# A change to a kernel

A Trainium2 kernel in raw Bass. Each change is traced through the code before it is run; then its result is given, and at the end why.

## The inputs

From the reference program:

~~~python
kernel_name = 'mk_macaron_d1_jaxref_r8_44e826'
~~~

The reference program's inputs, by name, type and shape:

~~~text
L0_attn_x: float32 [1, 2048, 128]
L0_attn_Wq: float32 [128, 128]
L0_attn_bq: float32 [128]
L0_attn_Wk: float32 [128, 128]
L0_attn_bk: float32 [128]
L0_attn_Wv: float32 [128, 128]
L0_attn_bv: float32 [128]
L0_attn_Wo: float32 [128, 128]
L0_attn_bo: float32 [128]
L0_ffn_ln1_w: float32 [128]
L0_ffn_ln2_w: float32 [128]
L0_ffn_wq: float32 [128, 128]
L0_ffn_wk: float32 [128, 64]
L0_ffn_wv: float32 [128, 64]
L0_ffn_wo: float32 [128, 128]
L0_ffn_router_w: float32 [128, 8]
L0_ffn_w_gate: float32 [8, 128, 448]
L0_ffn_w_up: float32 [8, 128, 448]
L0_ffn_w_down: float32 [8, 448, 128]
~~~

## The kernel

This version passes the check below. Parts that the changes do not touch are left out, as marked.

~~~python
import numpy as np
import concourse.bass as bass
from concourse import mybir
F32 = mybir.dt.float32
BF16 = mybir.dt.bfloat16
I32 = mybir.dt.int32
ALU = mybir.AluOpType
ACT = mybir.ActivationFunctionType
AX = mybir.AxisListType
T, D = 2048, 128
TT = T // 128
H, HD = 16, 8
HPG = 4
NG = H // HPG
CH = 512
NC = T // CH
TPC = CH // 128
KROWS = 96
GUARD = 9 * HD
E, M = 8, 448
MC, MR = 4, 112
# ... lines 22 to 27 stand in the diff
TOPK = 2
NSLOT = (TOPK * T + E * 127) // 128
ROW = D + 2
SB, MB = 3, 3
PB = 3
MD = 4
XR, OR = 8, 4
def core_schedule():
    chunks = []
# ... lines 37 to 39 left out
    for j, (g, c) in enumerate(chunks):
# ... lines 41 to 44 left out
            units += [(j, qt, h, some, c) for h in range(0, HPG, some)]
        todo += [("rowmax",) + u + (k == len(units) - 1,) for k, u in enumerate(units)]
    steps = [(j, kt) for j, (g, c) in enumerate(chunks) for kt in range(TPC * (c + 1))]
    events = []
    hop = 190.0
# ... lines 50 to 57 stand in the diff
        bank = turn % MB
        limit = max(limit, pe)
        if split_due and (max(split_due[0][1], banks[bank]) <= limit or
                          forced and (done == len(todo) or todo[done][1] > until)):
            j, at = split_due.pop(0)
            pe = max(pe, banks[bank], at) + 220
            dve = max(dve, pe + hop) + 1000
# ... lines 65 to 76 stand in the diff
            _, j, qt, h, some, kc, final = todo[done]
            g, c = chunks[j]
            if not forced and (banks[bank] > limit or j > now + MD - 1 or operands[g] > limit):
                return False
            width = min(CH, (TPC * c + qt + 1) * 128 - kc * CH) * some
            pe = max(pe, banks[bank], operands[g]) + width / 2.4 + 3 + (56 * some if kc == c else 0)
# ... lines 83 to 98 left out
    for s in range(len(steps) + 1):
# ... lines 100 to 115 left out
        if s:
            pj, pk = steps[s - 1]
            n = CH - max(0, pk - TPC * chunks[pj][1]) * 128
            main(exp_at[HPG * s - 1] + hop, 4 * n / 2.4 + 60, min(j, len(chunks) - 1))
            values_at[s - 1] = pe
            events.append(("values", s - 1, pj, pk))
# ... lines 122 to 129 stand in the diff
        return nc.alloc_sbuf_tensor(name, shape, dt)
    xs = sb("xs", [128, TT, D])
    x1 = sb("x1", [128, TT, D])
    hT = sb("hT", [128, T])
    qa = sb("qa", [128, 2, HPG, T], BF16)
    ka = sb("ka", [128, 2, HPG, T], BF16)
# ... lines 136 to 138 left out
    onat = sb("onat", [128, TT, D])
    arena = sb("arena", [128, 11 * CH])
    hn = onat
    def tmp(n):
        return arena[:, n * CH:(n + 1) * CH]
    otf = sb("otf", [128, 2, CH])
    rec = sb("rec", [128, 2, CH])
# ... lines 146 to 152 stand in the diff
    wus = sb("wus", [128, E, M])
    wds = sb("wds", [128, E, MC, D])
    pay = arena[:, 0:TOPK * TT * ROW].rearrange("p (k t c) -> p k t c", k=TOPK, c=ROW)
    xr0 = TOPK * TT * ROW
    xring = arena[:, xr0:xr0 + XR * ROW].rearrange("p (b c) -> p b c", b=XR)
    xt = hT[:, 0:2 * 128].rearrange("p (b t) -> p b t", b=2)
    obuf = hT[:, 256:256 + OR * D].rearrange("p (b d) -> p b d", b=OR)
    padrow = sb("padrow", [128, ROW])
    rowid = sb("rowid", [128, TOPK, TT], I32)
    below = sb("below", [128, 128])
    ones = sb("ones", [128, 128])
    kstep = sb("kstep", [128, TT])
    jstep = sb("jstep", [128, NSLOT])
    before = sb("before", [128, E, E])
    inti = sb("inti", [128, NSLOT + TT], I32)
    rw = sb("rw", [128, NSLOT * E])
    cnt = sb("cnt", [128, 4, E])
    posf = sb("posf", [128, TOPK, TT])
    posi = sb("posi", [128, TOPK, TT], I32)
    etf = sb("etf", [128, NSLOT])
    eti = sb("eti", [128, NSLOT], I32)
    identf = sb("identf", [128, 128])
# ... lines 175 to 178 left out
    rev = sb("rev", [128, E])
    stats = sb("stats", [128, TT, 6])
    mv = sb("mv", [128, TT, 2])
    rst = sb("rst", [128, 4, TT])
# ... lines 183 to 187 left out
    gw = rec[:, :, :].rearrange("p a (b t e) -> p (a b) t e", t=TT, e=E)
    gs = sb("gs", [128, 6, TT])
    ps = nc.alloc_psum_tensor("ps", [128, 8, CH], F32)
    pflat = probs[:, :, :, :].rearrange("p a h t -> p (a h t)")
    sgb = [pflat[:, i * CH:i * CH + M] for i in (0, 1)]
    acb = [pflat[:, i * CH:i * CH + M] for i in (2, 3)]
    atb = [pflat[0:MR, i * CH:(i + 1) * CH].rearrange("p (c t) -> p c t", c=MC) for i in (4, 5)]
    qsplit = nc.dram_tensor("qsplit", [3, 128, T], BF16, kind="Internal").ap()
    ksplit = nc.dram_tensor("ksplit", [5, 128, T], BF16, kind="Internal").ap()
# ... lines 197 to 202 stand in the diff
        sems.append(s)
        return s
    load_s = sem("load_s")
    const_s = sem("const_s")
    dve_s = sem("dve_s")
    pool_s = sem("pool_s")
# ... lines 209 to 226 left out
    first_s = [sem(f"first{c}_s") for c in range(NC)]
    ld_s = [sem(f"ld{g}_s") for g in range(NG)]
# ... lines 229 to 231 left out
    mm_s = sem("mm_s")
    mfree_s = sem("mfree_s")
    mx_s = sem("mx_s")
    m3_s = sem("m3_s")
    mrow_s = [sem(f"mrow{k}_s") for k in range(MD)]
    gd_s = [sem(f"gd{k}_s") for k in range(MD)]
    otf_s = sem("otf_s")
# ... lines 239 to 247 stand in the diff
    sd2_s = sem("sd2_s")
    h2_s = sem("h2_s")
    h2p_s = sem("h2p_s")
    h2t_s = sem("h2t_s")
    lg_s = sem("lg_s")
    mxl_s = sem("mxl_s")
    ex_s = sem("ex_s")
    rk_s = sem("rk_s")
    rank_s = sem("rank_s")
# ... lines 257 to 270 left out
    fin_s = [sem(f"fin{k}_s") for k in range(TOPK)]
# ... lines 272 to 275 left out
    chunks, events, _ = core_schedule()
# ... lines 277 to 284 left out
    def load_operands(sp, g, cols, done):
        b, heads, rows = g % 2, slice(g * HPG, (g + 1) * HPG), 3 * HD
        for r in range(3):
            for src, at, dst in ((qsplit, 0, qa), (ksplit, r * HD, ka)):
                sp.dma_start(dst[r * rows:(r + 1) * rows, b, :, cols],
                             src.rearrange("l (i h) t -> (l i) h t", h=H)[at:at + rows, heads, cols]
# ... lines 291 to 308 stand in the diff
            pool.iota(revi[:, :], pattern=[[-1, E]], base=E, channel_multiplier=0).then_inc(pool_s, 1)
            pool.iota(inti[:, 0:NSLOT], pattern=[[1, NSLOT]], base=0, channel_multiplier=0).then_inc(pool_s, 1)
            pool.iota(inti[:, NSLOT:], pattern=[[128, TT]], base=0, channel_multiplier=0).then_inc(pool_s, 1)
            pool.iota(rowid[:, :, :], pattern=[[T, TOPK], [128, TT]], base=0, channel_multiplier=1).then_inc(pool_s, 1)
            pool.memset(padrow[:, :], 0.0).then_inc(pool_s, 1)
            pool.memset(below[:, :], 0.0).then_inc(pool_s, 1)
            pool.memset(ones[:, :], 1.0).then_inc(pool_s, 1)
            pool.memset(before[:, :, :], 0.0).then_inc(pool_s, 1)
            pool.wait_ge(pool_s, n + 8)
            pool.iota(padrow[:, D + 1:D + 2].bitcast(I32), pattern=[[0, 1]], base=TOPK * T,
                      channel_multiplier=1).then_inc(const_s, 1)
            pool.affine_select(out=below[:, :], in_=below[:, :], compare_op=ALU.is_ge, fill=1.0,
                               base=0, pattern=[[-1, 128]], channel_multiplier=1).then_inc(const_s, 1)
            pool.affine_select(out=before[:, :, :], in_=before[:, :, :], compare_op=ALU.is_ge, fill=1.0,
                               base=0, pattern=[[-1, E], [1, E]], channel_multiplier=0).then_inc(const_s, 1)
            pool.tensor_copy(jstep[:, :], inti[:, 0:NSLOT]).then_inc(const_s, 1)
            pool.tensor_copy(kstep[:, :], inti[:, NSLOT:]).then_inc(const_s, 1)
            for tile in (identf, identb):
                pool.affine_select(out=tile[:, :], in_=tile[:, :], compare_op=ALU.not_equal, fill=1.0,
                                   base=0, pattern=[[-1, 128]], channel_multiplier=1).then_inc(const_s, 1)
            pool.affine_select(out=mask_rows[:, :], in_=mask_rows[:, :], compare_op=ALU.is_ge, fill=MASKED,
                               base=0, pattern=[[-1, 128]], channel_multiplier=1).then_inc(const_s, 1)
            pool.affine_select(out=mask_cols[:, :], in_=mask_cols[:, :], compare_op=ALU.is_ge, fill=MASKED,
                               base=0, pattern=[[1, 128]], channel_multiplier=-1).then_inc(const_s, 1)
            pool.tensor_copy(rev[:, :], revi[:, :]).then_inc(const_s, 1)
            pool.wait_ge(const_s, 10)
# ... lines 335 to 341 stand in the diff
        with nc.Block() as block:
            @block.sync
            def _(sp):
                one = bass.ds(layer, 1)
                sp.dma_start(w5s[:, :, :], w5[one].rearrange("o p w d -> (o p) w d")).then_inc(par_s, 16)
                sp.dma_start(b4s[:, :], b4[one].rearrange("o p w -> (o p) w")).then_inc(par_s, 16)
                sp.dma_start(vbc[:, :, :].rearrange("p v d -> p (v d)"),
                             vecs[one].broadcast_to([128, 4 * D])).then_inc(par_s, 16)
                sp.dma_start(wos[:, :], wo_w[one].rearrange("o p d -> (o p) d")).then_inc(par_s, 16)
# ... lines 351 to 369 left out
                for ev in events:
                    if ev[0] == "maxout":
# ... lines 372 to 376 left out
                        sp.dma_start(guard[j % MD].rearrange("l r t -> r l t"), m3[:, j % MD, :, :]).then_inc(gd_s[j % MD], 16)
                        sp.wait_ge(gd_s[j % MD], 16 * (j // MD + 1))
                        sp.dma_start(qa[GUARD:GUARD + 3, g % 2, :, c * CH:(c + 1) * CH],
                                     guard[j % MD].rearrange("l (h q) t -> l h (q t)", h=HPG)).then_inc(mrow_s[j % MD], 16)
                    elif ev[0] == "reload" and ev[1] + 2 < NG:
# ... lines 382 to 387 stand in the diff
                sp.wait_ge(reset_s, 16)
            @block.vector
            def _(dve):
                n = [0]
                def link(ins):
                    n[0] += 1
                    ins.then_inc(dve_s, 1)
                    dve.wait_ge(dve_s, n[0])
# ... lines 396 to 401 left out
                dve.tensor_scalar(rst[:, 0, :], mv[:, :, 1], LN_EPS, None, ALU.add).then_inc(var_s, 1)
# ... lines 403 to 412 left out
                dve.tensor_scalar(rst[:, 1, :], rst[:, 1, :], 1.0 / D, RMS_EPS, ALU.mult, ALU.add).then_inc(var_s, 1)
                dve.wait_ge(std_s, 2)
                link(dve.reciprocal(rst[:, 1, :], rst[:, 1, :]))
                with dve.If(layer == 1):
                    dve.memset(rst[:, 3, :], 1.0).then_inc(dve_s, 1)
                with dve.If(layer != 1):
                    dve.tensor_copy(rst[:, 3, :], rst[:, 1, :]).then_inc(dve_s, 1)
                n[0] += 1
                dve.wait_ge(dve_s, n[0])
                dve.wait_ge(par_s, 80)
                def norms(c):
# ... lines 424 to 427 left out
                    for t in range(TPC * c, TPC * (c + 1)):
                        dve.scalar_tensor_tensor(hn[:, t, :], x1[:, t, :], rst[:, 3, t:t + 1], vbc[:, V_LN1, :],
                                                 ALU.mult, ALU.mult).then_inc(hn_s, 1)
                norms(0)
                norms(1)
                def remainder(i):
                    dve.wait_ge(y0_s, i + 1)
                    dve.tensor_tensor(tmp(6 + i % 2), tmp(4 + i % 2), parts(i)[:, 0, :], ALU.subtract).then_inc(r_s, 1)
                for c in range(NC):
                    cols = slice(c * CH, (c + 1) * CH)
                    for which in (0, 1):
# ... lines 439 to 441 left out
                        for k in (0, 1):
                            dve.wait_ge(proj_s, 2 * i + k + 1)
                            dve.scalar_tensor_tensor(tmp(2 * (i % 2) + k), ps[:, 2 + 2 * which + k, :],
                                                     b4s[:, 2 * which + k:2 * which + k + 1], rtab[:, k, cols],
                                                     ALU.add, ALU.mult).then_inc(rope_s, 1)
# ... lines 447 to 453 left out
                    dve.tensor_tensor(vv[:, TPC * c:TPC * (c + 1), :, 0:HD],
                                      ps[:, 6 + c % 2, :].rearrange("p (t h d) -> p t h d", t=TPC, h=H),
                                      vbc[:, V_BV:V_BV + 1, :].rearrange("p o (h d) -> p o h d", h=H).broadcast_to(
                                          [128, TPC, H, HD]), ALU.add).then_inc(vv_s, 1)
                dve.wait_ge(y2_s, 2 * NC - 2)
                remainder(2 * NC - 1)
                dve.wait_ge(y_s, 2 * NC)
                dve.wait_ge(vv_s, NC)
                dve.memset(ps[:, 6:8, :], 0.0).then_inc(ot0_s, 1)
                mi = 0
                n = [0]
                def link(ins):
                    n[0] += 1
                    ins.then_inc(dvb_s, 1)
# ... lines 468 to 474 stand in the diff
                    if kind == "rowmax":
                        _, j, qt, h0, some, kc, final = ev
                        g, c = chunks[j]
                        w = min(CH, (TPC * c + qt + 1) * 128 - kc * CH)
                        dve.tensor_reduce(mpart[:, j % MD, h0:h0 + some, qt, kc],
                                          ps[:, bank, 0:some * w].rearrange("p (h w) -> p h w", h=some),
                                          axis=AX.X, op=ALU.max).then_inc(mfree_s, 1)
                        if final:
                            dve.wait_ge(mfree_s, mi)
# ... lines 484 to 487 left out
                    elif kind == "maxout":
# ... lines 489 to 491 left out
                        src = ps[0:16, bank, 0:128]
                        link(dve.tensor_copy(m3[:, j % MD, 0, :], src))
                        dve.tensor_tensor(mr, src, m3[:, j % MD, 0, :], ALU.subtract).then_inc(mfree_s, 1)
                        dve.wait_ge(mfree_s, mi)
                        link(dve.tensor_copy(m3[:, j % MD, 1, :], mr))
                        dve.tensor_tensor(m3[:, j % MD, 2, :], mr, m3[:, j % MD, 1, :],
                                          ALU.subtract).then_inc(m3_s, 1)
                    elif kind == "normalise":
                        j = ev[1]
                        g, c = chunks[j]
                        turned = ps[:, bank, :].rearrange("p (q h r) -> p q h r", q=TPC, r=32)
                        link(dve.reciprocal(rden[:, :, :, :], turned[:, :, :, HD:HD + 1]))
                        dve.tensor_tensor(
                            onat[:, TPC * c:TPC * (c + 1), 32 * g:32 * g + 32].rearrange("p q (h i) -> p q h i", i=HD),
                            turned[:, :, :, 0:HD], rden[:, :, :, :].broadcast_to([128, TPC, HPG, HD]),
# ... lines 507 to 512 stand in the diff
                    pool.memset(guard_rows(b), 0.0).then_inc(zero_s, 1)
                pool.wait_ge(zero_s, 2)
                def third(i):
                    pool.wait_ge(y1_s, i + 1)
                    pool.tensor_tensor(parts(i)[:, 2, :], tmp(6 + i % 2), parts(i)[:, 1, :],
                                       ALU.subtract).then_inc(y2_s, 1)
                for i in range(2 * NC):
# ... lines 520 to 522 left out
                    pool.tensor_tensor(tmp(4 + i % 2), tmp(2 * (i % 2)), tmp(2 * (i % 2) + 1),
                                       ALU.add).then_inc(y_s, 1)
# ... lines 525 to 527 left out
                pool.wait_ge(y2_s, 2 * NC)
                for ev in events:
                    if ev[0] == "reload" and ev[1] + 2 < NG:
                        pool.wait_ge(scores_s, group_end(ev[1]))
                        pool.memset(guard_rows(ev[1] % 2), 0.0).then_inc(zero_s, 1)
                        pool.wait_ge(zero_s, ev[1] + 3)
            @block.scalar
            def _(act):
                act.wait_ge(var_s, 1)
                act.activation(rst[:, 0, :], rst[:, 0, :], ACT.Sqrt).then_inc(std_s, 1)
                act.wait_ge(var_s, 2)
                act.activation(rst[:, 1, :], rst[:, 1, :], ACT.Sqrt).then_inc(std_s, 1)
                def second(i):
                    act.wait_ge(r_s, i + 1)
                    act.activation(parts(i)[:, 1, :], tmp(6 + i % 2), ACT.Copy).then_inc(y1_s, 1)
                def turned(c):
                    act.wait_ge(htp_s, c + 1)
                    act.activation(hT[:, c * CH:(c + 1) * CH], ps[:, c % 2, :], ACT.Copy).then_inc(ht_s, 1)
                turned(0)
                for c in range(NC):
                    if c + 1 < NC:
                        turned(c + 1)
                    for i in (2 * c, 2 * c + 1):
# ... lines 551 to 553 left out
                        act.activation(parts(i)[:, 0, :], tmp(4 + i % 2), ACT.Copy).then_inc(y0_s, 1)
# ... lines 555 to 557 left out
                for ev in events:
                    if ev[0] == "scores":
                        _, s, j, kt, h = ev
# ... lines 561 to 568 left out
                    elif ev[0] == "evacuate":
                        j = ev[1]
                        act.wait_ge(pv_s, sum(TPC * (c + 1) for _, c in chunks[:j + 1]))
                        if j >= 2:
                            act.wait_ge(otn_s, j - 1)
                        act.activation(otf[:, j % 2, :], ps[:, 6 + j % 2, :], ACT.Copy).then_inc(otf_s, 1)
            @block.tensor
            def _(pe):
# ... lines 577 to 585 left out
                for c in range(NC):
# ... lines 587 to 597 left out
                    for k in range(TPC):
                        t = TPC * c + k
                        ins = pe.matmul(ps[:, 6 + c % 2, k * 128:(k + 1) * 128], hT[:, t * 128:(t + 1) * 128],
                                        w5s[:, W_V, :], start=True, stop=True)
                    ins.then_inc(vp_s, 1)
                pe.wait_ge(rope_s, 4 * NC)
                pe.wait_ge(vv_s, NC)
                mi = 0
# ... lines 606 to 612 stand in the diff
                        mi += 1
                    if kind == "rowmax":
                        _, j, qt, h0, some, kc, final = ev
                        g, c = chunks[j]
# ... lines 617 to 622 left out
                        for k in range(some):
                            dst = ps[:, bank, k * n:(k + 1) * n]
# ... lines 625 to 629 left out
                        ins.then_inc(mm_s, 1)
                    elif kind == "maxout":
                        j = ev[1]
                        pe.wait_ge(mx_s, j + 1)
                        pe.transpose(ps[0:16, bank, 0:128], mx[:, j % MD, :], identf[:, :]).then_inc(mm_s, 1)
                    elif kind == "normalise":
                        j = ev[1]
                        pe.wait_ge(otf_s, j + 1)
# ... lines 638 to 643 stand in the diff
                        g, c = chunks[j]
                        b = g % 2
                        if kt == 0 and h == 0:
                            pe.wait_ge(mrow_s[j % MD], 16 * (j // MD + 1))
                        q0 = max(0, kt - TPC * c) * 128
                        n = CH - q0
# ... lines 650 to 653 left out
                        dst = ps[:, u % SB, 0:n]
# ... lines 655 to 660 left out
                    elif kind == "values":
                        _, s, j, kt = ev
# ... lines 663 to 667 left out
                        for h in range(HPG):
                            ins = pe.matmul(ps[32 * h:32 * h + HD + 1, 6 + j % 2, q0:CH],
                                            vv[:, kt, g * HPG + h, :], probs[:, s % 2, h, 0:CH - q0],
                                            start=kt == 0, stop=kt == TPC * (c + 1) - 1)
                        ins.then_inc(pv_s, 1)
# ... lines 673 to 822 stand in the diff
                with pool.If(layer != 1):
                    for k in range(TOPK):
                        for t in range(TT):
                            pool.indirect_dma_start(sent, bass.IndirectOffsetOnAxis(ap=posi[:, k, t:t + 1], axis=0),
                                                    pay[:, k, t, :], None).then_inc(sent_s, 16)
# ... lines 828 to 834 left out
                    pool.wait_ge(sent_s, 16 * TOPK * TT)
                    for k in range(OR):
                        pool.wait_ge(res_s[k], 16 * len(range(k, NSLOT, OR)))
                    pool.dma_reset(swdge_sems)
            @block.sync
            def _(sp):
                with sp.If(layer != 1):
                    sp.wait_ge(sent_s, 16 * TOPK * TT)
# ... lines 843 to 847 left out
                    for k in range(OR):
                        sp.wait_ge(res_s[k], 16 * len(range(k, NSLOT, OR)))
# ... lines 850 to 854 left out
            def _(pe):
                def turn(u):
# ... lines 857 to 859 left out
                    pe.transpose(ps[:, 7, 0:128], xring[:, u % XR, 0:D], identf[:, :]).then_inc(xtp_s, 1)
# ... lines 861 to 896 left out
            def _(act):
                def copy_turned(u):
# ... lines 899 to 901 left out
                    act.activation(xt[:, u % 2, :], ps[:, 7, 0:128], ACT.Copy).then_inc(xt_s, 1)
                with act.If(layer != 1):
                    copy_turned(0)
                    for i in range(NSLOT + 1):
                        if i + 1 < NSLOT:
                            copy_turned(i + 1)
                        if i < NSLOT:
# ... lines 909 to 911 left out
                            act.activation(sgb[i % 2], ps[:, 2 * (i % 2), 0:M], ACT.Silu).then_inc(sg_s, 1)
                        if i:
# ... lines 914 to 917 left out
                            act.activation(atb[u % 2], ps[0:MR, 4 + u % 2, :].rearrange("p (c t) -> p c t", c=MC),
                                           ACT.Copy).then_inc(at_s, 1)
            @block.vector
            def _(dve):
                with dve.If(layer != 1):
                    for i in range(NSLOT + 2):
                        if i < NSLOT:
# ... lines 925 to 929 left out
                            dve.scalar_tensor_tensor(acb[i % 2], sgb[i % 2], xring[:, i % XR, D:D + 1],
                                                     ps[:, 2 * (i % 2) + 1, 0:M], ALU.mult, ALU.mult).then_inc(ac_s, 1)
                        if i >= 2:
# ... lines 933 to 936 left out
                            dve.tensor_copy(obuf[:, u % OR, :], ps[:, 6, 0:D]).then_inc(ob_s, 1)
                    flat = x1[:, :, :].rearrange("p t d -> p (t d)")
                    for k in range(TOPK):
                        dve.wait_ge(fin_s[k], 16)
                        dve.tensor_tensor(flat, flat, arena[:, k * T:(k + 1) * T], ALU.add).then_inc(end_s, 1)
                        dve.wait_ge(end_s, k + 1)
                    dve.scalar_tensor_tensor(xs[:, :, :].rearrange("p t d -> p (t d)"), flat, 0.5,
                                             xs[:, :, :].rearrange("p t d -> p (t d)"),
                                             ALU.mult, ALU.add).then_inc(end_s, 1)
        nc.all_engine_barrier(sems_to_clear=all_sems)
    with nc.Block() as block:
        @block.sync
        def _(sp):
            sp.dma_start(out.rearrange("(t p) d -> p t d", p=128), xs[:, :, :]).then_inc(load_s, 16)
            sp.wait_ge(load_s, 16)
# ... lines 952 to 978 left out
    zero, one = np.zeros(D, np.float32), np.ones(D, np.float32)
# ... lines 980 to 1007 left out
~~~

## The check

Each version is built for the chip and then run in the instruction-level simulator with its race detector on. The run must end, and the outputs must be finite and agree with the reference within bounds. A version can fail by a data race, a semaphore race, a deadlock, NaN or inf, wrong values, a read of memory that it has not written, or a refusal by the build. The simulator fills memory that was never written with NaN and refuses most reads of bytes that still belong to an earlier tile. The race detector takes semaphore waits and drains, with what follows from them, as order. Queue order serves between TensorE's matmuls and transposes, except in the row-tile case below; on another engine it does not order a compute instruction's write after an earlier compute instruction's read, whatever the distance. It also counts as data races, when nothing orders them, two engines on one PSUM bank and 32-partition quadrant, reads included; two matmuls from different row tiles of one tiling mode into one bank and quadrant; and two Pool instructions in which different Q7 cores both read or both write the same 16 partitions, the cores being counted from each operand's start partition. A wait on an engine's compute instruction covers its earlier compute instructions. Most reads of SBUF or PSUM bytes last written under another tensor's name are refused, padding included.

## Change 1, to the kernel above

~~~diff
--- before.py
+++ after.py
@@ -22,6 +22,7 @@
 NLAYER = 3
 SCALE = float(1.0 / np.sqrt(np.float32(HD)))
 MASKED = -1e30
+ONES = float(np.array([0x3F803F80], np.uint32).view(np.float32)[0])
 LN_EPS, RMS_EPS = 1e-5, 1e-6
 W_Q, W_QR, W_K, W_KR, W_V = range(5)
 V_LN1, V_BV, V_BO, V_LN2 = range(4)
@@ -50,8 +51,20 @@
     pe = dve = act = 0.0
     banks = [0.0] * MB
     turn = done = 0
-    split_due, turn_due, ready = [], [], {}
+    split_due, late, ready = [], [], {}
     operands = [0.0, 0.0] + [float("inf")] * (NG - 2)
+    def run_late(bank):
+        nonlocal pe, dve
+        kind, j, at = late.pop(0)
+        pe = max(pe, at, banks[bank]) + (900 if kind == "project" else 450)
+        dve = max(dve, pe + hop) + {"normalise": 500, "turn": 650, "project": 2600}[kind]
+        banks[bank] = dve + hop - (2000 if kind == "project" else 0)
+        events.append((kind, j))
+        c = j if kind != "normalise" else chunks[j][1]
+        if kind == "normalise" and chunks[j][0] == NG - 1:
+            late.insert(0, ("turn", c, dve + hop))
+        elif kind == "turn":
+            late.insert(0, ("project", c, dve + hop))
     def fill(until, now, limit=0.0):
         nonlocal pe, dve, turn, done
         forced = until is not None
@@ -65,12 +78,8 @@
             banks[bank] = dve - 400 + hop
             ready[j] = dve + 5500
             events.append(("maxout", j))
-        elif turn_due and max(turn_due[0][1], banks[bank]) <= limit:
-            j, at = turn_due.pop(0)
-            pe = max(pe, at, banks[bank]) + 900
-            dve = max(dve, pe + hop) + 400
-            banks[bank] = dve + hop
-            events.append(("normalise", j))
+        elif late and max(late[0][2], banks[bank]) <= limit:
+            run_late(bank)
         else:
             if done == len(todo):
                 return False
@@ -122,8 +131,10 @@
             if pj != j:
                 events.append(("evacuate", pj))
                 act = max(act, pe + hop) + 480
-                turn_due.append((pj, act + hop))
-    events += [("normalise", j) for j, _ in turn_due]
+                late.append(("normalise", pj, act + hop))
+    while late:
+        run_late(turn % MB)
+        turn += 1
     return chunks, events, pe
 def macaron_kernel(nc, x_in, w5, b4, vecs, wo_w, rope, router, w_gate, w_up, w_down, out):
     def sb(name, shape, dt=F32):
@@ -146,7 +157,6 @@
     w5s = otf[:, :, :].rearrange("p a t -> p (a t)")[:, 0:5 * D].rearrange("p (w d) -> p w d", w=5)
     b4s = sb("b4s", [128, 4])
     vbc = sb("vbc", [128, 4, D])
-    oT = arena[:, 0:T]
     wos = sb("wos", [128, D])
     rts = sb("rts", [128, E])
     wgs = sb("wgs", [128, E, M])
@@ -197,6 +207,7 @@
     guard = nc.dram_tensor("guard", [MD, 3, 16, 128], BF16, kind="Internal").ap()
     sent = nc.dram_tensor("sent", [NSLOT * 128, ROW], F32, kind="Internal").ap()
     results = nc.dram_tensor("results", [TOPK * T, D], F32, kind="Internal").ap()
+    weights_s = nc.alloc_semaphore("weights_s")
     sems = []
     def sem(name):
         s = nc.alloc_semaphore(name)
@@ -239,9 +250,6 @@
     rec_s = sem("rec_s")
     otn_s = sem("otn_s")
     dvb_s = sem("dvb_s")
-    otp_s = sem("otp_s")
-    ot_s = sem("ot_s")
-    wo_s = sem("wo_s")
     dvc_s = sem("dvc_s")
     x2_s = sem("x2_s")
     ms_s = sem("ms_s")
@@ -291,18 +299,18 @@
                              ).then_inc(done, 16)
     def guard_rows(b):
         return qa[64:96, b, :, :].rearrange("p h t -> p (h t)").bitcast(F32)
+    def key_guard(b):
+        return ka[64:96, b, :, :].rearrange("p h t -> p (h t)").bitcast(F32)
     with nc.Block() as block:
         @block.sync
         def _(sp):
             sp.dma_start(xs[:, :, :], x_in.rearrange("(t p) d -> p t d", p=128)).then_inc(load_s, 16)
-            sp.dma_start(rts[:, :], router).then_inc(load_s, 16)
-            sp.dma_start(wgs[:, :, :], w_gate.rearrange("e d m -> d e m")).then_inc(load_s, 16)
-            sp.dma_start(wus[:, :, :], w_up.rearrange("e d m -> d e m")).then_inc(load_s, 16)
-            sp.dma_start(wds[0:MR, :, :, :], w_down.rearrange("e (c p) d -> p e c d", p=MR)).then_inc(load_s, 16)
-            sp.wait_ge(load_s, 80)
+            sp.wait_ge(load_s, 16)
         @block.gpsimd
         def _(pool):
-            n = 0
+            pool.memset(key_guard(1), ONES).then_inc(pool_s, 1)
+            pool.wait_ge(pool_s, 1)
+            n = 1
             for tile, value in ((identf, 0.0), (identb, 0.0), (mask_rows, 0.0), (mask_cols, 0.0)):
                 pool.memset(tile[:, :], value).then_inc(pool_s, 1)
                 n += 1
@@ -335,7 +343,7 @@
         @block.vector
         def _(dve):
             dve.memset(vv[:, :, :, :], 1.0).then_inc(dve_s, 1)
-            dve.memset(ka[64:96, :, :, :], 1.0).then_inc(dve_s, 1)
+            dve.memset(key_guard(0), ONES).then_inc(dve_s, 1)
             dve.wait_ge(dve_s, 2)
     nc.all_engine_barrier(sems_to_clear=all_sems)
     with nc.Fori(0, NLAYER) as layer:
@@ -382,6 +390,12 @@
                         sp.wait_ge(zero_s, ev[1] + 3)
                         load_operands(sp, ev[1] + 2, slice(0, T), ld_s[ev[1] + 2])
                         if ev[1] == 0:
+                            with sp.If(layer == 0):
+                                for dst, src in ((rts[:, :], router), (wgs[:, :, :], w_gate.rearrange("e d m -> d e m")),
+                                                 (wus[:, :, :], w_up.rearrange("e d m -> d e m")),
+                                                 (wds[0:MR, :, :, :],
+                                                  w_down.rearrange("e (c p) d -> p e c d", p=MR))):
+                                    sp.dma_start(dst, src).then_inc(weights_s, 16)
                             sp.dma_start(sent.rearrange("(j p) c -> p j c", p=128),
                                          padrow[:, :].rearrange("p (o c) -> p o c", o=1).broadcast_to([128, NSLOT, ROW])
                                          ).then_inc(reset_s, 16)
@@ -468,7 +482,7 @@
                     dve.wait_ge(dvb_s, n[0])
                 for ev in events:
                     kind = ev[0]
-                    if kind in ("rowmax", "maxout", "normalise"):
+                    if kind in ("rowmax", "maxout", "normalise", "turn", "project"):
                         bank = SB + mi % MB
                         mi += 1
                         dve.wait_ge(mm_s, mi)
@@ -507,6 +521,27 @@
                             ALU.mult).then_inc(mfree_s, 1)
                         dve.wait_ge(mfree_s, mi)
                         dve.engine_nop().then_inc(otn_s, 1)
+                    elif kind == "turn":
+                        c = ev[1]
+                        dve.tensor_copy(hT[:, c * CH:(c + 1) * CH], ps[:, bank, :]).then_inc(mfree_s, 1)
+                    elif kind == "project":
+                        c = ev[1]
+                        rows = slice(TPC * c, TPC * (c + 1))
+                        y = rec[:, 0, :].rearrange("p (t d) -> p t d", d=D)
+                        dve.tensor_tensor(y, ps[:, bank, :].rearrange("p (t d) -> p t d", d=D),
+                                          vbc[:, V_BO:V_BO + 1, :].broadcast_to([128, TPC, D]),
+                                          ALU.add).then_inc(mfree_s, 1)
+                        dve.wait_ge(mfree_s, mi)
+                        with dve.If(layer == 1):
+                            dve.tensor_tensor(xs[:, rows, :], xs[:, rows, :], y, ALU.add).then_inc(x2_s, 1)
+                        with dve.If(layer != 1):
+                            dve.tensor_tensor(x1[:, rows, :], x1[:, rows, :], y, ALU.add).then_inc(x2_s, 1)
+                        dve.wait_ge(x2_s, c + 1)
+                        for k in range(TPC):
+                            t = TPC * c + k
+                            ins = dve.tensor_tensor_reduce(rec[:, 1, k * D:(k + 1) * D], x1[:, t, :], x1[:, t, :],
+                                                           1.0, 0.0, ALU.mult, ALU.add, rst[:, 2, t:t + 1])
+                        link(ins)
             @block.gpsimd
             def _(pool):
                 for b in (0, 1):
@@ -606,7 +641,7 @@
                 pe.wait_ge(ot0_s, 1)
                 for ev in events:
                     kind = ev[0]
-                    if kind in ("rowmax", "maxout", "normalise"):
+                    if kind in ("rowmax", "maxout", "normalise", "turn", "project"):
                         bank = SB + mi % MB
                         if mi >= MB:
                             pe.wait_ge(mfree_s, mi - MB + 1)
@@ -638,6 +673,22 @@
                         for k in range(TPC):
                             ins = pe.transpose(ps[:, bank, k * 128:(k + 1) * 128],
                                                otf[:, j % 2, k * 128:(k + 1) * 128], identf[:, :])
+                        ins.then_inc(mm_s, 1)
+                        written = mi
+                    elif kind == "turn":
+                        c = ev[1]
+                        pe.wait_ge(mfree_s, written)
+                        for k in range(TPC):
+                            ins = pe.transpose(ps[:, bank, k * 128:(k + 1) * 128], onat[:, TPC * c + k, :], identf[:, :])
+                        ins.then_inc(mm_s, 1)
+                        written = mi
+                    elif kind == "project":
+                        c = ev[1]
+                        pe.wait_ge(mfree_s, written)
+                        for k in range(TPC):
+                            t = TPC * c + k
+                            ins = pe.matmul(ps[:, bank, k * 128:(k + 1) * 128], hT[:, t * 128:(t + 1) * 128],
+                                            wos[:, :], start=True, stop=True)
                         ins.then_inc(mm_s, 1)
                     elif kind == "scores":
                         _, s, j, kt, h = ev
@@ -673,150 +724,118 @@
         with nc.Block() as block:
             @block.tensor
             def _(pe):
-                def project(c):
-                    pe.wait_ge(ot_s, c + 1)
-                    if c >= 2:
-                        pe.wait_ge(x2_s, c - 1)
-                    for k in range(TPC):
-                        t = TPC * c + k
-                        ins = pe.matmul(ps[:, 2 + c % 2, k * 128:(k + 1) * 128], oT[:, t * 128:(t + 1) * 128],
-                                        wos[:, :], start=True, stop=True)
-                    ins.then_inc(wo_s, 1)
-                for c in range(NC):
-                    if c >= 2:
-                        pe.wait_ge(ot_s, c - 1)
-                    for k in range(TPC):
-                        ins = pe.transpose(ps[:, c % 2, k * 128:(k + 1) * 128], onat[:, TPC * c + k, :], identf[:, :])
-                    ins.then_inc(otp_s, 1)
-                    if c:
-                        project(c - 1)
-                project(NC - 1)
-                for c in range(NC):
-                    if c >= 2:
-                        pe.wait_ge(h2t_s, c - 1)
-                    for k in range(TPC):
-                        t = TPC * c + k
-                        pe.wait_ge(h2_s, t + 1)
-                        ins = pe.transpose(ps[:, 4 + c % 2, k * 128:(k + 1) * 128], pay[:, 0, t, 0:D], identf[:, :])
-                    ins.then_inc(h2p_s, 1)
-                for t in range(TT):
-                    pe.wait_ge(h2t_s, t // TPC + 1)
-                    ins = pe.matmul(ps[:, 6, t * E:(t + 1) * E], hT[:, t * 128:(t + 1) * 128], rts[:, :],
-                                    start=True, stop=True)
-                ins.then_inc(lg_s, 1)
-                pe.wait_ge(rk_s, 1)
-                taken = gw[:, 5, :, :].rearrange("p t e -> p (t e)")
-                pe.matmul(ps[:, 7, 0:TT * E], below[:, :], taken, start=True, stop=True)
-                pe.matmul(ps[:, 7, TT * E:2 * TT * E], ones[:, :], taken, start=True, stop=True).then_inc(rank_s, 1)
+                with pe.If(layer != 1):
+                    for c in range(NC):
+                        if c >= 2:
+                            pe.wait_ge(h2t_s, c - 1)
+                        for k in range(TPC):
+                            t = TPC * c + k
+                            pe.wait_ge(h2_s, t + 1)
+                            ins = pe.transpose(ps[:, 4 + c % 2, k * 128:(k + 1) * 128], pay[:, 0, t, 0:D], identf[:, :])
+                        ins.then_inc(h2p_s, 1)
+                    pe.wait_ge(weights_s, 64)
+                    for t in range(TT):
+                        pe.wait_ge(h2t_s, t // TPC + 1)
+                        ins = pe.matmul(ps[:, 6, t * E:(t + 1) * E], hT[:, t * 128:(t + 1) * 128], rts[:, :],
+                                        start=True, stop=True)
+                    ins.then_inc(lg_s, 1)
+                    pe.wait_ge(rk_s, 1)
+                    taken = gw[:, 5, :, :].rearrange("p t e -> p (t e)")
+                    pe.matmul(ps[:, 7, 0:TT * E], below[:, :], taken, start=True, stop=True)
+                    pe.matmul(ps[:, 7, TT * E:2 * TT * E], ones[:, :], taken, start=True, stop=True).then_inc(rank_s, 1)
             @block.scalar
             def _(act):
-                for c in range(NC):
-                    act.wait_ge(otp_s, c + 1)
-                    act.activation(oT[:, c * CH:(c + 1) * CH], ps[:, c % 2, :], ACT.Copy).then_inc(ot_s, 1)
-                act.wait_ge(ms_s, 1)
-                act.activation(rst[:, 2, :], rst[:, 2, :], ACT.Sqrt).then_inc(sd2_s, 1)
-                for c in range(NC):
-                    act.wait_ge(h2p_s, c + 1)
-                    act.activation(hT[:, c * CH:(c + 1) * CH], ps[:, 4 + c % 2, :], ACT.Copy).then_inc(h2t_s, 1)
-                act.wait_ge(mxl_s, 1)
-                act.activation(gw[:, 0, :, :], gw[:, 0, :, :], ACT.Exp).then_inc(ex_s, 1)
+                with act.If(layer != 1):
+                    act.wait_ge(ms_s, 1)
+                    act.activation(rst[:, 2, :], rst[:, 2, :], ACT.Sqrt).then_inc(sd2_s, 1)
+                    for c in range(NC):
+                        act.wait_ge(h2p_s, c + 1)
+                        act.activation(hT[:, c * CH:(c + 1) * CH], ps[:, 4 + c % 2, :], ACT.Copy).then_inc(h2t_s, 1)
+                    act.wait_ge(mxl_s, 1)
+                    act.activation(gw[:, 0, :, :], gw[:, 0, :, :], ACT.Exp).then_inc(ex_s, 1)
             @block.vector
             def _(dve):
-                n = [0]
-                def link(ins):
-                    n[0] += 1
-                    ins.then_inc(dvc_s, 1)
-                    dve.wait_ge(dvc_s, n[0])
-                for c in range(NC):
-                    dve.wait_ge(wo_s, c + 1)
-                    rows = slice(TPC * c, TPC * (c + 1))
-                    link(dve.tensor_tensor(rec[:, 0, :].rearrange("p (t d) -> p t d", d=D),
-                                           ps[:, 2 + c % 2, :].rearrange("p (t d) -> p t d", d=D),
-                                           vbc[:, V_BO:V_BO + 1, :].broadcast_to([128, TPC, D]), ALU.add))
-                    y = rec[:, 0, :].rearrange("p (t d) -> p t d", d=D)
-                    with dve.If(layer == 1):
-                        dve.tensor_tensor(xs[:, rows, :], xs[:, rows, :], y, ALU.add).then_inc(x2_s, 1)
-                    with dve.If(layer != 1):
-                        dve.tensor_tensor(x1[:, rows, :], x1[:, rows, :], y, ALU.add).then_inc(x2_s, 1)
-                    dve.wait_ge(x2_s, c + 1)
-                for t in range(TT):
-                    ins = dve.tensor_tensor_reduce(hn[:, t, :], x1[:, t, :], x1[:, t, :], 1.0, 0.0,
-                                                   ALU.mult, ALU.add, rst[:, 2, t:t + 1])
-                link(ins)
-                dve.tensor_scalar(rst[:, 2, :], rst[:, 2, :], 1.0 / D, RMS_EPS, ALU.mult, ALU.add).then_inc(ms_s, 1)
-                dve.wait_ge(sd2_s, 1)
-                link(dve.reciprocal(rst[:, 3, :], rst[:, 2, :]))
-                for t in range(TT):
-                    dve.scalar_tensor_tensor(pay[:, 0, t, 0:D], x1[:, t, :], rst[:, 3, t:t + 1], vbc[:, V_LN2, :],
-                                             ALU.mult, ALU.mult).then_inc(h2_s, 1)
-                dve.wait_ge(lg_s, 1)
-                lg = ps[:, 6, 0:TT * E].rearrange("p (t e) -> p t e", e=E)
-                shape = [128, TT, E]
-                def wide(k):
-                    return gs[:, k, :].rearrange("p (t o) -> p t o", o=1).broadcast_to(shape)
-                revb = rev[:, :].rearrange("p (o e) -> p o e", o=1).broadcast_to(shape)
-                link(dve.tensor_reduce(gs[:, 0, :], lg, axis=AX.X, op=ALU.max))
-                dve.tensor_tensor(gw[:, 0, :, :], lg, wide(0), ALU.subtract).then_inc(mxl_s, 1)
-                dve.wait_ge(ex_s, 1)
-                link(dve.tensor_reduce(gs[:, 1, :], gw[:, 0, :, :], axis=AX.X, op=ALU.add))
-                link(dve.reciprocal(gs[:, 0, :], gs[:, 1, :]))
-                link(dve.tensor_tensor(gw[:, 1, :, :], gw[:, 0, :, :], wide(0), ALU.mult))
-                def pick(src, dst, peak, at):
-                    link(dve.tensor_reduce(gs[:, peak, :], src, axis=AX.X, op=ALU.max))
-                    link(dve.tensor_tensor(gw[:, 7, :, :], src, wide(peak), ALU.is_equal))
-                    link(dve.tensor_tensor(gw[:, 7, :, :], gw[:, 7, :, :], revb, ALU.mult))
-                    link(dve.tensor_reduce(gs[:, at, :], gw[:, 7, :, :], axis=AX.X, op=ALU.max))
-                    link(dve.tensor_tensor(dst, revb, wide(at), ALU.is_equal))
-                pick(gw[:, 1, :, :], gw[:, 2, :, :], 2, 3)
-                link(dve.scalar_tensor_tensor(gw[:, 3, :, :], gw[:, 2, :, :], -2.0, gw[:, 1, :, :], ALU.mult, ALU.add))
-                pick(gw[:, 3, :, :], gw[:, 4, :, :], 4, 3)
-                dve.tensor_tensor(gw[:, 5, :, :], gw[:, 2, :, :], gw[:, 4, :, :], ALU.add).then_inc(rk_s, 1)
-                link(dve.tensor_tensor(gs[:, 5, :], gs[:, 2, :], gs[:, 4, :], ALU.add))
-                link(dve.reciprocal(gs[:, 0, :], gs[:, 5, :]))
-                for k in range(TOPK):
-                    dve.tensor_tensor(pay[:, k, :, D], gs[:, 2 + 2 * k, :], gs[:, 0, :], ALU.mult)
-                dve.wait_ge(rank_s, 1)
-                tot = gw[:, 0, :, :]
-                link(dve.tensor_copy(tot, ps[:, 7, TT * E:2 * TT * E].rearrange("p (t e) -> p t e", e=E)))
-                a, b = tot, 3
-                step = 1
-                while step < TT:
-                    dst = gw[:, b, :, :]
-                    dve.tensor_copy(dst[:, 0:step, :], a[:, 0:step, :])
-                    link(dve.tensor_tensor(dst[:, step:TT, :], a[:, step:TT, :], a[:, 0:TT - step, :], ALU.add))
-                    a, b = dst, 10 - b
-                    step *= 2
-                total = a[:, TT - 1:TT, :]
-                link(dve.tensor_tensor(gw[:, 6, :, :], a, tot, ALU.subtract))
-                over = rw[:, 0:E * TT].rearrange("p (e k) -> p e k", e=E)
-                link(dve.tensor_tensor(over, total.rearrange("p o e -> p e o").broadcast_to([128, E, TT]),
-                                       kstep[:, :].rearrange("p (o k) -> p o k", o=1).broadcast_to([128, E, TT]),
-                                       ALU.is_gt))
-                link(dve.tensor_reduce(cnt[:, 0, :], over, axis=AX.X, op=ALU.add))
-                tri = rw[:, 0:E * E].rearrange("p (e f) -> p e f", e=E)
-                link(dve.tensor_tensor(tri, cnt[:, 0:1, :].broadcast_to([128, E, E]), before[:, :, :], ALU.mult))
-                link(dve.tensor_reduce(cnt[:, 1, :], tri, axis=AX.X, op=ALU.add))
-                link(dve.tensor_tensor(cnt[:, 2, :], cnt[:, 0, :], cnt[:, 1, :], ALU.add))
-                past = rw[:, 0:NSLOT * E].rearrange("p (j e) -> p j e", e=E)
-                link(dve.tensor_tensor(past, jstep[:, :].rearrange("p (j o) -> p j o", o=1).broadcast_to([128, NSLOT, E]),
-                                       cnt[:, 2:3, :].broadcast_to([128, NSLOT, E]), ALU.is_ge))
-                link(dve.tensor_reduce(etf[:, :], past, axis=AX.X, op=ALU.add))
-                dve.tensor_scalar(eti[:, :], etf[:, :], float(E - 1), None, ALU.min)
-                link(dve.tensor_scalar(cnt[:, 3, :], cnt[:, 1, :], 128.0, None, ALU.mult))
-                link(dve.tensor_tensor(gw[:, 6, :, :], gw[:, 6, :, :], cnt[:, 3:4, :].broadcast_to([128, TT, E]), ALU.add))
-                link(dve.tensor_tensor(gw[:, 6, :, :], gw[:, 6, :, :],
-                                       ps[:, 7, 0:TT * E].rearrange("p (t e) -> p t e", e=E), ALU.add))
-                link(dve.tensor_tensor(gw[:, 3, :, :], gw[:, 6, :, :], gw[:, 2, :, :], ALU.mult))
-                link(dve.tensor_tensor(gw[:, 7, :, :], gw[:, 6, :, :], gw[:, 4, :, :], ALU.mult))
-                dve.tensor_reduce(posf[:, 0, :], gw[:, 3, :, :], axis=AX.X, op=ALU.add)
-                link(dve.tensor_reduce(posf[:, 1, :], gw[:, 7, :, :], axis=AX.X, op=ALU.add))
-                link(dve.tensor_copy(posi[:, :, :], posf[:, :, :]))
+                with dve.If(layer != 1):
+                    n = [0]
+                    def link(ins):
+                        n[0] += 1
+                        ins.then_inc(dvc_s, 1)
+                        dve.wait_ge(dvc_s, n[0])
+                    dve.tensor_scalar(rst[:, 2, :], rst[:, 2, :], 1.0 / D, RMS_EPS, ALU.mult, ALU.add).then_inc(ms_s, 1)
+                    dve.wait_ge(sd2_s, 1)
+                    link(dve.reciprocal(rst[:, 3, :], rst[:, 2, :]))
+                    for t in range(TT):
+                        dve.scalar_tensor_tensor(pay[:, 0, t, 0:D], x1[:, t, :], rst[:, 3, t:t + 1], vbc[:, V_LN2, :],
+                                                 ALU.mult, ALU.mult).then_inc(h2_s, 1)
+                    dve.wait_ge(lg_s, 1)
+                    lg = ps[:, 6, 0:TT * E].rearrange("p (t e) -> p t e", e=E)
+                    shape = [128, TT, E]
+                    def wide(k):
+                        return gs[:, k, :].rearrange("p (t o) -> p t o", o=1).broadcast_to(shape)
+                    revb = rev[:, :].rearrange("p (o e) -> p o e", o=1).broadcast_to(shape)
+                    link(dve.tensor_reduce(gs[:, 0, :], lg, axis=AX.X, op=ALU.max))
+                    dve.tensor_tensor(gw[:, 0, :, :], lg, wide(0), ALU.subtract).then_inc(mxl_s, 1)
+                    dve.wait_ge(ex_s, 1)
+                    link(dve.tensor_reduce(gs[:, 1, :], gw[:, 0, :, :], axis=AX.X, op=ALU.add))
+                    link(dve.reciprocal(gs[:, 0, :], gs[:, 1, :]))
+                    link(dve.tensor_tensor(gw[:, 1, :, :], gw[:, 0, :, :], wide(0), ALU.mult))
+                    def pick(src, dst, peak, at):
+                        link(dve.tensor_reduce(gs[:, peak, :], src, axis=AX.X, op=ALU.max))
+                        link(dve.tensor_tensor(gw[:, 7, :, :], src, wide(peak), ALU.is_equal))
+                        link(dve.tensor_tensor(gw[:, 7, :, :], gw[:, 7, :, :], revb, ALU.mult))
+                        link(dve.tensor_reduce(gs[:, at, :], gw[:, 7, :, :], axis=AX.X, op=ALU.max))
+                        link(dve.tensor_tensor(dst, revb, wide(at), ALU.is_equal))
+                    pick(gw[:, 1, :, :], gw[:, 2, :, :], 2, 3)
+                    link(dve.scalar_tensor_tensor(gw[:, 3, :, :], gw[:, 2, :, :], -2.0, gw[:, 1, :, :], ALU.mult, ALU.add))
+                    pick(gw[:, 3, :, :], gw[:, 4, :, :], 4, 3)
+                    dve.tensor_tensor(gw[:, 5, :, :], gw[:, 2, :, :], gw[:, 4, :, :], ALU.add).then_inc(rk_s, 1)
+                    link(dve.tensor_tensor(gs[:, 5, :], gs[:, 2, :], gs[:, 4, :], ALU.add))
+                    link(dve.reciprocal(gs[:, 0, :], gs[:, 5, :]))
+                    for k in range(TOPK):
+                        dve.tensor_tensor(pay[:, k, :, D], gs[:, 2 + 2 * k, :], gs[:, 0, :], ALU.mult)
+                    dve.wait_ge(rank_s, 1)
+                    tot = gw[:, 0, :, :]
+                    link(dve.tensor_copy(tot, ps[:, 7, TT * E:2 * TT * E].rearrange("p (t e) -> p t e", e=E)))
+                    a, b = tot, 3
+                    step = 1
+                    while step < TT:
+                        dst = gw[:, b, :, :]
+                        dve.tensor_copy(dst[:, 0:step, :], a[:, 0:step, :])
+                        link(dve.tensor_tensor(dst[:, step:TT, :], a[:, step:TT, :], a[:, 0:TT - step, :], ALU.add))
+                        a, b = dst, 10 - b
+                        step *= 2
+                    total = a[:, TT - 1:TT, :]
+                    link(dve.tensor_tensor(gw[:, 6, :, :], a, tot, ALU.subtract))
+                    over = rw[:, 0:E * TT].rearrange("p (e k) -> p e k", e=E)
+                    link(dve.tensor_tensor(over, total.rearrange("p o e -> p e o").broadcast_to([128, E, TT]),
+                                           kstep[:, :].rearrange("p (o k) -> p o k", o=1).broadcast_to([128, E, TT]),
+                                           ALU.is_gt))
+                    link(dve.tensor_reduce(cnt[:, 0, :], over, axis=AX.X, op=ALU.add))
+                    tri = rw[:, 0:E * E].rearrange("p (e f) -> p e f", e=E)
+                    link(dve.tensor_tensor(tri, cnt[:, 0:1, :].broadcast_to([128, E, E]), before[:, :, :], ALU.mult))
+                    link(dve.tensor_reduce(cnt[:, 1, :], tri, axis=AX.X, op=ALU.add))
+                    link(dve.tensor_tensor(cnt[:, 2, :], cnt[:, 0, :], cnt[:, 1, :], ALU.add))
+                    past = rw[:, 0:NSLOT * E].rearrange("p (j e) -> p j e", e=E)
+                    link(dve.tensor_tensor(past, jstep[:, :].rearrange("p (j o) -> p j o", o=1).broadcast_to([128, NSLOT, E]),
+                                           cnt[:, 2:3, :].broadcast_to([128, NSLOT, E]), ALU.is_ge))
+                    link(dve.tensor_reduce(etf[:, :], past, axis=AX.X, op=ALU.add))
+                    dve.tensor_scalar(eti[:, :], etf[:, :], float(E - 1), None, ALU.min)
+                    link(dve.tensor_scalar(cnt[:, 3, :], cnt[:, 1, :], 128.0, None, ALU.mult))
+                    link(dve.tensor_tensor(gw[:, 6, :, :], gw[:, 6, :, :], cnt[:, 3:4, :].broadcast_to([128, TT, E]), ALU.add))
+                    link(dve.tensor_tensor(gw[:, 6, :, :], gw[:, 6, :, :],
+                                           ps[:, 7, 0:TT * E].rearrange("p (t e) -> p t e", e=E), ALU.add))
+                    link(dve.tensor_tensor(gw[:, 3, :, :], gw[:, 6, :, :], gw[:, 2, :, :], ALU.mult))
+                    link(dve.tensor_tensor(gw[:, 7, :, :], gw[:, 6, :, :], gw[:, 4, :, :], ALU.mult))
+                    dve.tensor_reduce(posf[:, 0, :], gw[:, 3, :, :], axis=AX.X, op=ALU.add)
+                    link(dve.tensor_reduce(posf[:, 1, :], gw[:, 7, :, :], axis=AX.X, op=ALU.add))
+                    link(dve.tensor_copy(posi[:, :, :], posf[:, :, :]))
             @block.gpsimd
             def _(pool):
-                pool.wait_ge(h2_s, TT)
-                for k in range(TOPK):
-                    pool.tensor_copy(pay[:, k, :, D + 1].bitcast(I32), rowid[:, k, :])
-                pool.tensor_copy(pay[:, 1, :, 0:D], pay[:, 0, :, 0:D])
+                with pool.If(layer != 1):
+                    pool.wait_ge(h2_s, TT)
+                    for k in range(TOPK):
+                        pool.tensor_copy(pay[:, k, :, D + 1].bitcast(I32), rowid[:, k, :])
+                    pool.tensor_copy(pay[:, 1, :, 0:D], pay[:, 0, :, 0:D])
         with nc.Block() as block:
             @block.gpsimd
             def _(pool):
~~~

### Trace

**1. Hunks in order.**
- `ONES`: the float with bits 0x3F803F80.
- `core_schedule`: `turn_due` becomes `late`. It holds "normalise", "turn" and "project", and `run_late` appends these to `events`.
- `oT` (an arena alias), `otp_s`, `ot_s` and `wo_s` are removed. `weights_s` is allocated outside `sems`.
- The four weight loads move from the first block to the "reload" event 0, under `layer == 0`. `load_s` now waits for 16.
- `ka[64:96]` is filled as F32 words, half by Pool and half by VectorE. `n` starts at 1.
- VectorE and TensorE gain "turn" and "project" events on banks 3 to 5. These touch `hT`, `rec`, `xs`, `x1`, `rst[:, 2]`, `x2_s`, `dvb_s`, `mfree_s` and `mm_s`.
- The routing block loses its projection and is wrapped in `If(layer != 1)`.

**2. Guard fill.** The low and high halves of 0x3F803F80 are both 0x3F80, which is bf16 1.0. `key_guard(b)` is 32 partitions by 4·2048 bf16, so 4096 F32 words, contiguous in `ka`. The two engines write different `b`. The Pool count is 1 + 4 tiles, so `n` = 5, plus eight instructions (revi, two inti, rowid, padrow, below, ones, before), which gives 13. That matches `pool.wait_ge(pool_s, n + 8)`. Operand loads reach only rows 0 to 71, so rows 72 to 95 keep their ones under the name `ka`.

**3. Weight loads.** Could TensorE read `rts` or `wgs` too early? Four DMAs add 16 each, and `pe.wait_ge(weights_s, 64)` needs all of them. In layer 0 it stands before the router matmuls, and TensorE runs the expert matmuls after it. In layer 2 the value is still 64 as far as the printed lines show, because `weights_s` does not go through `sem(...)` and so never enters `sems`. The line that builds `all_sems` is left out. Layer 1 reads no weights in the printed branches. The event with `ev[1] == 0` occurs once per layer and satisfies `ev[1] + 2 < NG`, so the loads are issued once. `load_s` is cleared at the barrier, and the last block's wait for 16 is its own.

**4. Event order.** A normalise entry joins the tail of `late` and is popped from the head. For g = 3 it inserts ("turn", c) at index 0, and the turn inserts ("project", c) there. No other normalise can therefore come between normalise, turn and project of one chunk, though rowmax and maxout may. The final `while late` ends, since each normalise makes at most two followers. Chunk construction is in left-out lines; `dve.wait_ge(x2_s, c + 1)` presumes ascending c within the last group, which the printed lines neither prove nor contradict.

**5. "turn" on TensorE.** `written = mi` is set at normalise, after `mi += 1`. If normalise is the 200th bank event, then `written` = 200 and the turn waits `mfree_s >= 200`. VectorE increments `mfree_s` once per bank event, in order. The 200th increment sits on the multiply that writes `onat`, so the last 32 columns of the chunk are in place. The other groups' columns come from earlier normalise events of the same FIFO, which that wait also covers. The turn sets `written` = its own number, and its `mfree_s` increment is on the copy into `hT`, so project's wait covers `hT`.

**6. Banks.** Take project as event 202: its bank is SB + 201 % 3 = 3. The generic `pe.wait_ge(mfree_s, mi - MB + 1)`, with `mi` still 201, asks for 199. That is event number 199, the former user of the bank (index 198). VectorE waits `mm_s >= 202` before reading. Each "turn" and "project" puts one `mm_s` on its last matmul, matmuls complete in order, and the single PSUM reader carries `mfree_s`. Four start matmuls in one bank write disjoint columns with no later accumulation; the Trainium skill's PSUM page says the flag clears bits and not data. No collision appears.

**7. Is `hT` free?** TensorE read it for the Q, K and V projections, all ahead of the events loop on that queue. VectorE's `mm_s` wait on a later matmul covers those reads. ScalarE's old writes were waited for by TensorE before it read. The later users (`h2` transposes, `xt`, `obuf`) belong to later blocks.

**8. "project" on VectorE.** `y` goes to `rec[:, 0]` with `mfree_s`, then `dve.wait_ge(mfree_s, mi)` orders the read. Exactly one of the two branches adds 1 to `x2_s`, and the wait for c + 1 passes: 1, 2, 3, 4. The next chunk's write of `y` follows the previous read through that wait. The reduces read `x1` after it, write disjoint `rec[:, 1, k*D:...]`, and the last goes through `link`, so the next chunk's rewrite is ordered. `norms` reads of `x1` and `rst` are covered by the later completed waits on VectorE. Left-out lines may alias `rec`; the printed normalise uses `rden`.

**9. Operands.** `wos` loads on `par_s`. VectorE waits `par_s >= 80` before `norms`, and TensorE reads `hn` after that, so the load is ordered transitively; the remaining 16 of the 80 lies in left-out lines. `vbc` is under the same wait. `tensor_tensor_reduce` was already used in this form with an SBUF output.

**10. Deadlock.** Could project delay a normalise until ScalarE's `act.wait_ge(otn_s, j - 1)` blocks? Evacuate 14 needs normalise 12. With ascending c, the 8 steps of chunk 13 and the 12 of chunk 14 lie between their readiness points, and fill serves `late` as soon as its head is due. Evacuate 15 needs normalise 13, behind at most turn 0 and project 0, with 12 and 16 steps between. TensorE and VectorE walk one list, so their mutual waits point backwards only.

**11. Routing block.** Removed waits were `otp_s`, `ot_s`, `wo_s` and the old `x2_s`; their work now ends in the previous block, as `onat` handoff across blocks already did. The last project ends in `link`, so `rst[:, 2]` is complete before `ms_s`. All four compute engines skip together in layer 1, where the expert block's printed branches also skip. Counts inside the branch are unchanged: `h2_s` 16, `h2t_s` 4. `gw` overwrites `rec` only then. The layer-1 reduce reads an `x1` that `norms` already read.

**12. Weighing.** No fault follows from the printed lines. The riskiest new access is TensorE reading `onat` and `hT` mid-loop, and `pe.wait_ge(mfree_s, written)` closes it. What remains is left-out aliasing of `rec` or `hT`, and chunk order. A pass is expected.

Verdict before the run: it passes the check (chance of passing: 82 in 100).

### Result

The version passed the check.

## Why change 1 passed

A near version failed with a data race:

~~~text
RaceCondition: Serialization hazard (Pool instruction with Q7 core 4 writing SBUF partitions 64-79 then Pool instruction with Q7 core 0 writing SBUF partitions 64-79): the earlier instruction is Pool instruction #17 and engine Pool is only synchronized with Pool instructions through #4 when the current instruction issues; two Q7 cores both reading, or both writing, the same 16 SBUF partitions at the same time can corrupt data and hang the Pool engine (seen on trn2 hardware). Make the Pool engine wait for the earlier instruction's completion before it issues the current one.
Earlier instruction:
[cut]
~~~

From that version to this one:

~~~diff
--- before.py
+++ after.py
@@ -309,5 +309,7 @@
         @block.gpsimd
         def _(pool):
-            n = 0
+            pool.memset(key_guard(1), ONES).then_inc(pool_s, 1)
+            pool.wait_ge(pool_s, 1)
+            n = 1
             for tile, value in ((identf, 0.0), (identb, 0.0), (mask_rows, 0.0), (mask_cols, 0.0)):
                 pool.memset(tile[:, :], value).then_inc(pool_s, 1)
@@ -321,6 +323,5 @@
             pool.memset(ones[:, :], 1.0).then_inc(pool_s, 1)
             pool.memset(before[:, :, :], 0.0).then_inc(pool_s, 1)
-            pool.memset(key_guard(1), ONES).then_inc(pool_s, 1)
-            pool.wait_ge(pool_s, n + 9)
+            pool.wait_ge(pool_s, n + 8)
             pool.iota(padrow[:, D + 1:D + 2].bitcast(I32), pattern=[[0, 1]], base=TOPK * T,
                       channel_multiplier=1).then_inc(const_s, 1)
~~~

The place that could most easily break is the new Pool fill of `ka[64:96]`. In a Pool compute instruction the Q7 cores are counted from the operand's start partition, so `pool.memset(key_guard(1), ONES)` has core 0 on partitions 64-79 and core 1 on 80-95. The constants filled around it start at partition 0, where core 4 owns 64-79. The Trainium skill's GPSIMD page says that consecutive Pool instructions are no barrier between cores. The message supplies the deciding rule: two cores both writing the same 16 partitions need a wait for the earlier instruction.

Here the guard fill is the block's first Pool instruction, and `pool.wait_ge(pool_s, 1)` directly after it holds every start-0 write back. The twelve later writes, four in the loop and eight after it, start at partition 0 and so agree on cores. The sum stays 13: `n` = 5, plus 8.

The near version issued the guard fill last, after `pool.memset(before[:, :, :], 0.0)`, and waited only afterwards with `n + 9` (also 13). Its message reports core 4 and then core 0 writing 64-79, with Pool synchronized only through #4. The later instruction is very likely the guard fill; the earlier, #17, is likely the memset of `before`. Order and wait are all that differ.

On a chip. No chip run of this version is shown, and a pass in the simulator leaves that open.

The trace in hindsight. The forecast was right. The decisive risk was never examined: step 2 recounted the `pool_s` total and noted that "The two engines write different `b`", but did not ask which Q7 core writes which partitions or what the wait for 1 is for. Step 12 then named `onat` and `hT` as riskiest. Step 10 is false at "fill serves `late` as soon as its head is due": `if split_due and ...` is tried first, and the `elif` also needs the bank free within `limit`. The other counts hold, among them 13, bank 3, 199 and 4096. Steps 3, 4, 8, 9 and 10 leaned partly on left-out lines, such as reload events and chunk order; the pass settles those doubts for the simulator only.

To carry over. When a Pool write that starts at a partition other than 0 is added beside writes that start at 0, map the Q7 cores of each operand from its start partition, and look for a completion wait between the two wherever different cores write the same 16 partitions.
